# A change to a kernel

A Trainium2 kernel in raw Bass. Each change is traced through the code before it is run; then its result is given, and at the end why.

## The inputs

From the reference program:

~~~python
kernel_name = 'mk_decoder_postln_d2_seqx_r8_b56c59'
~~~

The reference program's inputs, by name, type and shape:

~~~text
x: float32 [16, 64, 128]
ctx_1024: float32 [16, 64, 128]
mask_Bx1x1xS2_ik0: int32 [16, 1, 1, 64]
L0_attn_wq: float32 [128, 128]
L0_attn_bq: float32 [128]
L0_attn_wk: float32 [128, 128]
L0_attn_bk: float32 [128]
L0_attn_wv: float32 [128, 128]
L0_attn_bv: float32 [128]
L0_attn_wp: float32 [128, 128]
L0_attn_bp: float32 [128]
L0_xattn_Wq: float32 [128, 128]
L0_xattn_bq: float32 [128]
L0_xattn_Wk: float32 [128, 128]
L0_xattn_bk: float32 [128]
L0_xattn_Wv: float32 [128, 128]
L0_xattn_bv: float32 [128]
L0_xattn_Wo: float32 [128, 128]
L0_xattn_bo: float32 [128]
L0_ffn_gate_w: float32 [8, 128]
L0_ffn_wg: float32 [8, 512, 128]
L0_ffn_wu: float32 [8, 512, 128]
L0_ffn_wd: float32 [8, 128, 512]
L1_attn_W_qkv: float32 [128, 3072]
L1_attn_W_out: float32 [1024, 128]
L1_xattn_Wq: float32 [128, 128]
L1_xattn_Wk: float32 [128, 128]
L1_xattn_Wv: float32 [128, 128]
L1_xattn_Wo: float32 [128, 128]
L1_ffn_W_fc: float32 [512, 128]
L1_ffn_ln_w: float32 [512]
L1_ffn_ln_b: float32 [512]
L1_ffn_W_proj: float32 [128, 512]
~~~

## The kernel

This version passes the check below. Parts that the changes do not touch are left out, as marked.

~~~python
from contextlib import ExitStack
import numpy as np
import concourse.bass as bass
from concourse import mybir
F32 = mybir.dt.float32
BF16 = mybir.dt.bfloat16
F32R = mybir.dt.float32r
I32 = mybir.dt.int32
U32 = mybir.dt.uint32
ALU = mybir.AluOpType
ACT = mybir.ActivationFunctionType
AX = mybir.AxisListType
P = 128
# ... lines 14 to 18 left out
PAIRS = HEADS // 2
EXPERTS, INNER = 8, 512
CH = INNER // P
BANK = 512
# ... lines 23 to 35 left out
def constants():
# ... lines 37 to 46 left out
    for col, fill in ((C_FILL0, -1e9), (C_FILL1, -1e12)):
        for j, part in enumerate(bf16_parts(fill * np.sqrt(DH))):
# ... lines 49 to 53 left out
def decoder_kernel(nc, A, out):
    with ExitStack() as ctx:
        def sb(name, shape, dt=F32):
            return ctx.enter_context(nc.sbuf_tensor(name, shape, dt))
        def sem(name):
            return ctx.enter_context(nc.semaphore(name))
        running = {}
        class Mark:
            def __init__(self, name, total=0):
                if name not in running:
                    running[name] = [sem(name), 0]
                self.sem, self.base = running[name]
                running[name][1] += total
            def at(self, n):
                return self.sem, self.base + n
        def bc(ap, axis, n):
            shape = list(ap.shape)
            shape.insert(axis, n)
            return ap.unsqueeze(axis).to_broadcast(shape)
        table = nc.inline_tensor(constants(), "shape_constants").ap()
        PS = ctx.enter_context(nc.psum_tensor("banks", [P, 8, BANK], F32))
        B_S, B_PT, B_Y, B_OX, B_K, B_Q = 0, 2, 4, 5, 6, 7
        cst = sb("cst", [P, C_END])
        X = sb("X", [P, NT, P])
        XR = sb("XR", [P, NT, P])
        XT = sb("XT", [P, NT * P])
        CT = sb("CT", [P, NT * P])
        WT = sb("WT", [P, 12, P])
        PR = sb("PR", [P, 2, HEADS * SEQ])
        PT = sb("PT", [P, 2, PAIRS, P])
        WQKV = sb("WQKV", [P, 3 * HEADS * DW])
        WOUT = sb("WOUT", [P, PAIRS, P])
        FCW = sb("FCW", [P, 2, CH, P])
        FCT = sb("FCT", [P, 2, CH, P])
        lnwb = sb("lnwb", [P, 2, CH])
        gw = sb("gw", [8, P])
        gwT = sb("gwT", [P, 8])
        qkb = sb("qkb", [P, 2, 2, 2])
        bvc = sb("bvc", [P, 2])
        rowb = sb("rowb", [P, 2, P])
        mk = sb("mk", [P, NT, SEQ])
        mrb = sb("mrb", [6, NT, SEQ], BF16)
        idb = sb("idb", [P, P], BF16)
        caus = sb("caus", [P, SEQ], BF16)
        fills = sb("fills", [6, 2, P], BF16)
        QS = sb("QS", [P, 3, 2, P])
        TMP = sb("TMP", [P, 2, 4, SEQ])
        TC = sb("TC", [P, 2, 4, SEQ])
        TS = sb("TS", [P, 2, 4, SEQ])
        KT = sb("KT", [P, 2, 2, SEQ])
        KB = sb("KB", [P, 2, 2, 8, SEQ])
        VB = sb("VB", [P, 3, PAIRS, 2, 2, DH + 1])
        mx = sb("mx", [P, 2, HEADS])
        rs = sb("rs", [P, 2, HEADS])
        ysb = sb("ysb", [P, 2, P])
        yT = sb("yT", [P, 2, P])
        R = sb("R", [P, 2, P])
        stats = sb("stats", [P, 2, 6])
        mv = sb("mv", [P, 2, 2])
        ve = sb("ve", [P, 2, 1])
        rstd = sb("rstd", [P, 2, 1])
        hst = sb("hst", [P, 2, 16])
        half = sb("half", [P, 1])
        lg = sb("lg", [P, NT, 8])
        top = sb("top", [P, NT, 8])
        topi = sb("topi", [P, NT, 8], U32)
        topf = sb("topf", [P, NT, 2])
        pk = sb("pk", [P, 4, NT])
        comb = sb("comb", [P, 2, NT, EXPERTS])
        gam = sb("gam", [P, 8])
        U = sb("U", [P, 10240])
        XS = sb("XS", [P, 2, NT * P], F32R)
        WS = sb("WS", [P, 2, 3, 2, BANK], F32R)
        HS = sb("HS", [P, 2, 2, CH, BANK], F32R)
        ident = cst[:, C_ID:C_ID + P]
        def region(start, size, pattern=None, **k):
            v = U[:, start:start + size]
            return v.rearrange(pattern, **k) if pattern else v
        RAWW = region(0, 1536, "p (w f) -> p w f", w=12)
        CTXR = region(1536, 1024, "p (t f) -> p t f", t=NT)
        mki = region(2560, 512).bitcast(I32).rearrange("p (t k) -> p t k", t=NT)
        mri = U[0:6, 3072:3584].bitcast(I32).rearrange("p (t k) -> p t k", t=NT)
# ... lines 136 to 141 stand in the diff
        YW = [XR, WT[:, 0:PAIRS, :]]
        FH = region(0, 1024, "p (n i) -> p n i", n=2)
        FN = region(1024, 1024, "p (n i) -> p n i", n=2)
        FT = region(2048, 1024, "p (n c t) -> p n c t", n=2, c=CH)
        s_cst = sem("cst_loaded")
        s_x = sem("x_loaded")
        s_ctx = sem("ctx_loaded")
        s_w0 = sem("first_weights_loaded")
        s_w = sem("later_weights_loaded")
        s_b = sem("biases_loaded")
        s_m = sem("masks_loaded")
        s_raw = [sem("expert_weights_loaded_%d" % n) for n in range(4)]
        s_wide = sem("wide_weights_loaded")
        s_fc = sem("ternary_weights_loaded")
        s_half = sem("minus_half_set")
        s_mk0 = sem("masks_started")
        s_mk = sem("masks_made")
        s_bf = sem("bf16_identity_made")
        s_bfc = sem("bf16_constants_made")
        s_z = sem("blocks_zeroed")
        s_wz = sem("wide_blocks_zeroed")
        s_tern = sem("ternary_weights_made")
        s_out = sem("output_stored")
        WNAMES = ["L0_attn_wq", "L0_attn_wk", "L0_attn_wv", "L0_attn_wp",
                  "L0_xattn_Wq", "L0_xattn_Wk", "L0_xattn_Wv", "L0_xattn_Wo",
                  "L1_xattn_Wq", "L1_xattn_Wk", "L1_xattn_Wv", "L1_xattn_Wo"]
        block = ctx.enter_context(nc.Block())
        class Transposes:
            def __init__(self, name, groups, banks):
                self.groups, self.banks = groups, banks
                self.mm, self.copied = sem(name + "_transposed"), [sem(name + "_copied_act"), sem(name + "_copied_dve")]
            def pe(self, pe, some=None):
                for g in some or range(len(self.groups)):
                    waits, blocks, _ = self.groups[g]
                    for s, v in waits:
                        pe.wait_ge(s, v)
                    last = g - len(self.banks)
                    if last >= 0:
                        pe.wait_ge(self.copied[last % 2], last // 2 + 1)
                    bank = self.banks[g % len(self.banks)]
                    for n, (src, k) in enumerate(blocks):
                        m = pe.transpose(PS[:, bank, n * P:n * P + k], src, ident[0:k, 0:k])
                    m.then_inc(self.mm, 1)
            def copies(self, eng, part, some=None):
                for g in some or range(len(self.groups)):
                    if g % 2 != part:
                        continue
                    _, blocks, dst = self.groups[g]
                    eng.wait_ge(self.mm, g + 1)
                    src = PS[:, self.banks[g % len(self.banks)], 0:sum(k for _, k in blocks)]
                    if part == 0:
                        eng.activation(dst, src, ACT.Copy).then_inc(self.copied[0], 1)
                    else:
                        eng.tensor_copy(dst, src).then_inc(self.copied[1], 1)
            def done(self, eng, n=None):
                n = len(self.groups) if n is None else n
                eng.wait_ge(self.copied[0], (n + 1) // 2)
                if n > 1:
                    eng.wait_ge(self.copied[1], n // 2)
        def x_group(g):
            return ([(s_cst, 16), (s_x, 16)], [(X[:, 4 * g + j, :], P) for j in range(4)], XT[:, BANK * g:BANK * (g + 1)])
        def w_group(g):
            return ([(s_w, 16 * 9)] if g else [(s_w0, 16 * 4)], [(RAWW[:, 4 * g + j, :], P) for j in range(4)],
                    WT[:, 4 * g:4 * g + 4, :].rearrange("p w f -> p (w f)"))
        def c_group(g):
            return ([(s_ctx, 16)], [(CTXR[:, 4 * g + j, :], P) for j in range(4)], CT[:, BANK * g:BANK * (g + 1)])
        first = Transposes("first", [x_group(0), w_group(0), x_group(1)], [0, 1, 2])
        later = Transposes("later", [c_group(0), c_group(1), w_group(1), w_group(2),
                                      ([], [(gw[:, :], 8)], gwT[:, :])], [3, 4, 5, 0])
        fct = Transposes("ternary", [([(s_tern, 1 + n)], [(FCW[:, n, c, :], P) for c in range(CH)],
                                      FCT[:, n, :, :].rearrange("p c f -> p (c f)")) for n in range(2)], [6, 7])
        class Norm:
            def __init__(self, name):
                self.r = Mark("residual_summed", 0 if name == "experts" else NT)
                self.st = Mark("stats_made", NT)
                self.mv = Mark("variance_made", NT)
                self.ve = Mark("eps_added", NT)
                self.rstd = Mark("rstd_made", NT)
                self.ln = Mark("normed", NT)
                self.xmm = Mark("x_transposed", NT)
                self.xev = Mark("xT_copied", NT)
                self.xr = Mark("bias_added", NT)
# ... lines 224 to 237 left out
        class Stage:
# ... lines 239 to 248 left out
            def x_pe(self, pe, job):
# ... lines 250 to 257 left out
                pe.transpose(PS[:, B_OX, 2 * P:3 * P], X[:, i, :], ident).then_inc(self.norm.xmm.sem, 1)
            def x_act(self, act, job):
                i = job.i
                act.wait_ge(*self.norm.xmm.at(i + 1))
                act.activation(XT[:, i * P:(i + 1) * P], PS[:, B_OX, 2 * P:3 * P], ACT.Copy).then_inc(self.norm.xev.sem, 1)
# ... lines 263 to 296 left out
            def t_pe(self, pe, job):
                i, n = job.i, job.n
                pe.wait_ge(*(self.pn if self.wide else self.exp).at(i + 1))
                for m in range(2):
                    if job.before:
                        pe.wait_ge(*job.before.pt_read(m))
                    for r in range(4 * m, 4 * m + 4):
                        t = pe.transpose(PS[:, B_PT + m, P * (r % 4):P * (r % 4 + 1)], PR[:, n % 2, P * r:P * (r + 1)], ident)
                    t.then_inc(self.t_mm.sem, 1)
            def pt_act(self, act, job):
# ... lines 307 to 309 left out
                for m in range(2):
                    act.wait_ge(*self.t_mm.at(2 * i + m + 1))
                    act.activation(PT[:, n % 2, 4 * m:4 * m + 4, :].rearrange("p r q -> p (r q)"),
                                   PS[:, B_PT + m, :], ACT.Copy).then_inc(self.pt.sem, 1)
# ... lines 314 to 319 left out
        class Narrow(Stage):
            def __init__(self, name, w, src, rope=False, bias=None, fill=None, row=None, next_row=None):
# ... lines 322 to 324 left out
                self.k_mm, self.q_mm, self.v_mm = Mark("k_projected", NT), Mark("q_projected", NT), Mark("v_projected", NT)
                self.tmpk, self.tmpq, self.cosd, self.shuf, self.sind = (
                    Mark("k_copied", r), Mark("q_copied", r), Mark("times_cos", r), Mark("pairs_swapped", r), Mark("times_sin", r))
                self.k_ready, self.q_ready, self.v_ready = Mark("k_ready", NT), Mark("q_ready", NT), Mark("v_ready", NT)
                self.kb, self.s_mm = Mark("k_blocks_made", 2 * NT), Mark("scored", NT)
                self.max, self.sub, self.exp = Mark("row_max_made", NT), Mark("max_subtracted", NT), Mark("exponentials_made", NT)
                self.t_mm, self.pt, self.pv = Mark("p_transposed", 2 * NT), Mark("pT_copied", 2 * NT), Mark("v_weighed", NT)
                self.rec, self.yn, self.y_mm = Mark("reciprocals_made", NT), Mark("y_normalized", NT), Mark("y_transposed", NT)
                self.yt, self.o_mm = Mark("yT_copied", NT), Mark("y_projected", NT)
# ... lines 334 to 386 left out
            def va_pe(self, pe, job):
# ... lines 388 to 395 left out
                for r in range(PAIRS):
                    m = pe.matmul(PS[:, B_Y, 36 * r:36 * r + 36], PT[:, n % 2, r, :],
# ... lines 398 to 401 left out
            def y_pe(self, pe, job):
# ... lines 403 to 408 left out
                pe.transpose(PS[:, B_OX, 0:P], ysb[:, n % 2, :], ident).then_inc(self.y_mm.sem, 1)
# ... lines 410 to 413 left out
            def qk_act(self, act, job):
# ... lines 415 to 430 left out
                for b in range(2):
                    rows = slice(64 * b, 64 * b + 64)
                    if ab is None:
                        m = act.activation(QS[rows, n % 3, :, 64 * b:64 * b + 64],
                                           PS[rows, B_Q, 0:P].rearrange("p (g q) -> p g q", g=2), ACT.Copy)
# ... lines 436 to 440 left out
            def v_act(self, act, job):
# ... lines 442 to 446 left out
                for a in range(2):
                    rows = slice(64 * a, 64 * a + 64)
                    m = act.activation(VB[rows, n % 3, :, :, a, 0:DH].rearrange("p r b d -> p b r d"),
                                       PS[rows, B_Y, 384:512].rearrange("p (b r d) -> p b r d", b=2, d=DH), ACT.Copy)
                m.then_inc(self.v_ready.sem, 1)
            def y_act(self, act, job):
                i, n = job.i, job.n
                act.wait_ge(*self.y_mm.at(i + 1))
                if i >= 2:
                    act.wait_ge(*self.o_mm.at(i - 1))
                if self.bias is None:
                    m = act.activation(yT[:, n % 2, :], PS[:, B_OX, 0:P], ACT.Copy)
# ... lines 459 to 499 left out
            def y_dve(self, dve, job):
# ... lines 501 to 508 left out
                if i >= 2:
                    dve.wait_ge(*self.y_mm.at(i - 1))
# ... lines 511 to 538 left out
        class Wide(Stage):
            wide = True
            def __init__(self, name):
                self.scale, self.row = float(DW) ** -0.5, None
                self.f_mm, self.f_act, self.f_dve = Mark("wide_projected"), Mark("wide_copied_act"), Mark("wide_copied_dve")
                self.s_mm = Mark("scored", NT)
                self.max, self.sub, self.exp = Mark("row_max_made", NT), Mark("max_subtracted", NT), Mark("exponentials_made", NT)
                self.sum, self.rec, self.pn = Mark("wide_summed", NT), Mark("reciprocals_made", NT), Mark("wide_p_normalized", NT)
                self.t_mm, self.pt, self.pv = Mark("p_transposed", 2 * NT), Mark("pT_copied", 2 * NT), Mark("v_weighed", 2 * NT)
                self.yt, self.o_mm = Mark("yT_copied", 2 * NT), Mark("y_projected", NT)
# ... lines 549 to 609 left out
            def weigh(self, pe, job, m):
# ... lines 611 to 622 left out
                for r in range(4 * m, 4 * m + 4):
                    for b in range(2):
                        t = pe.matmul(PS[:, B_Y, P * (r % 4) + 64 * b:P * (r % 4) + 64 * b + 64],
                                      VW[:, n % 3, b, r].rearrange("p a d -> p (a d)"),
                                      PT[:, n % 2, r, 64 * b:64 * b + 64], start=True, stop=True)
# ... lines 628 to 643 left out
            def copy(self, eng, part, o, s):
                return eng.activation(o, s, ACT.Copy) if part == 0 else eng.tensor_copy(o, s)
# ... lines 646 to 665 left out
            def ya_act(self, act, job, m=0):
# ... lines 667 to 670 left out
                act.activation(YW[n % 2][:, 4 * m:4 * m + 4, :].rearrange("p u q -> p (u q)"),
                               PS[:, B_Y, :], ACT.Copy).then_inc(self.yt.sem, 1)
# ... lines 673 to 688 left out
        class Ternary(Stage):
            def __init__(self, name):
                self.row = None
                self.abs, self.gsum, self.thr, self.low = (
                    Mark("magnitudes_summed"), Mark("magnitude_totals_made"), Mark("thresholds_made"), Mark("negatives_found"))
                self.h_mm, self.gelu, self.st, self.mv = (
                    Mark("hidden_projected"), Mark("gelu_made"), Mark("hidden_stats_made"), Mark("hidden_variance_made"))
                self.ve, self.rstd, self.n = Mark("hidden_eps_added"), Mark("hidden_rstd_made"), Mark("hidden_normed")
                self.t_mm, self.ht, self.o_mm = Mark("hidden_transposed"), Mark("hiddenT_copied"), Mark("ternary_projected")
# ... lines 698 to 764 left out
            def va_pe(self, pe, job):
# ... lines 766 to 771 left out
                for c in range(CH):
                    m = pe.transpose(PS[:, B_PT, P * c:P * (c + 1)], FN[:, i % 2, P * c:P * (c + 1)], ident)
                m.then_inc(self.t_mm.sem, 1)
            def ya_act(self, act, job):
# ... lines 776 to 779 left out
                for c in range(CH):
# ... lines 781 to 783 left out
            def o_pe(self, pe, job):
# ... lines 785 to 790 left out
                for c in range(CH):
                    m = pe.matmul(PS[:, B_OX, P:2 * P], FT[:, i % 2, c, :], FCT[:, 1, c, :], start=(c == 0), stop=(c == CH - 1))
# ... lines 793 to 842 left out
        def at(tiles, j):
            return tiles[j] if 0 <= j < len(tiles) else None
# ... lines 845 to 869 left out
                if v and not (v.stage.wide or (y and y.stage.wide)):
                    v.stage.va_pe(pe, v)
                if v:
                    v.stage.vb_pe(pe, v)
                x = at(tiles, j - 6)
                if x:
                    x.stage.x_pe(pe, x)
        def stream_act(act, tiles, extra):
            for j in range(len(tiles) + DEPTH):
                y = at(tiles, j - 5)
                if y:
                    y.stage.y_act(act, y)
                b, q, v = at(tiles, j), at(tiles, j - 1), at(tiles, j - 2)
                if q:
                    q.stage.qkw_copies(act, 0, q)
                if b:
                    b.stage.qk_act(act, b)
                if v:
                    v.stage.vw_copies(act, 0, v)
                    v.stage.v_act(act, v)
                extra(act, j)
                t = at(tiles, j - 3)
                if t:
                    t.stage.pt_act(act, t)
                w = at(tiles, j - 4)
                if w:
                    w.stage.ya_act(act, w)
                if v:
                    v.stage.exp_act(act, v)
                if w:
                    w.stage.yb_act(act, w)
                x = at(tiles, j - 6)
                if x:
                    x.stage.x_act(act, x)
        def stream_dve(dve, tiles, extra):
            for j in range(len(tiles) + DEPTH):
                y = at(tiles, j - 5)
                if y:
                    y.stage.y_dve(dve, y)
                x = at(tiles, j - 6)
                if x:
                    x.stage.ln_dve(dve, x)
                t = at(tiles, j - 3)
                if t:
                    t.stage.sum_dve(dve, t)
                v = at(tiles, j - 2)
                if v:
                    v.stage.max_dve(dve, v)
                if t and isinstance(t.stage, Ternary):
                    t.stage.hidden_dve(dve, t)
                b, q = at(tiles, j), at(tiles, j - 1)
                if q:
                    q.stage.qkw_copies(dve, 1, q)
                early = v and v.stage.wide
                if b and early:
                    b.stage.qk_dve(dve, b)
                if v:
                    v.stage.vw_copies(dve, 1, v)
                extra(dve, j)
                if y:
                    y.stage.r_dve(dve, y)
                if b and not early:
                    b.stage.qk_dve(dve, b)
        def stream_pool(pool, tiles):
            for j in range(len(tiles) + DEPTH):
                b = at(tiles, j - 1)
                if b:
                    b.stage.blocks_pool(pool, b)
                b = at(tiles, j)
                if b:
                    b.stage.cos_pool(pool, b)
                t = at(tiles, j - 3)
                if t:
                    t.stage.norm_pool(pool, t)
                    t.stage.hidden_pool(pool, t)
                y = at(tiles, j - 5)
                if y:
                    y.stage.rsqrt_pool(pool, y)
                x = at(tiles, j - 6)
                if x:
# ... lines 950 to 956 stand in the diff
                self.gate_mm, self.gate_read = Mark("logits_made"), Mark("logits_copied")
                self.top, self.topi = Mark("logits_sorted"), Mark("experts_ranked")
                self.diff, self.e2, self.den = Mark("logit_difference_made"), Mark("second_exponential_made"), Mark("pair_sum_made")
                self.p1, self.p2, self.oh, self.comb = (
                    Mark("first_weight_made"), Mark("second_weight_made"), Mark("choices_made"), Mark("expert_weights_made"))
                self.g_mm, self.u_mm, self.silu, self.mul = (
                    Mark("gates_projected"), Mark("ups_projected"), Mark("silu_made"), Mark("hidden_made"))
                self.d_mm, self.acc = Mark("downs_projected"), Mark("expert_added")
                self.w_mm, self.w_hi, self.w_lo = (
# ... lines 966 to 971 stand in the diff
                e, w = g // 3, g % 3
                if e >= 2:
                    eng.wait_ge(*(self.g_mm, self.u_mm, self.d_mm)[w].at(8 * (e - 1)))
            def weights_pe(self, pe, g):
                e = g // 3
                if g % 3 == 0:
                    pe.wait_ge(s_raw[e % 4], 48 * (e // 4 + 1))
                if g >= 2:
                    pe.wait_ge(*self.w_lo.at(g - 1))
                for c in range(CH):
                    m = pe.transpose(PS[:, 6 + g % 2, P * c:P * (c + 1)], RAW[:, e % 4, g % 3, P * c:P * (c + 1)], ident)
                m.then_inc(self.w_mm.sem, 1)
            def weights_act(self, act, g):
                act.wait_ge(*self.w_mm.at(g + 1))
                self.weights_free(act, g)
                act.activation(WS[:, g // 3 % 2, g % 3, 0, :], PS[:, 6 + g % 2, :], ACT.Copy).then_inc(self.w_hi.sem, 1)
            def weights_dve(self, dve, g):
                dve.wait_ge(*self.w_hi.at(g + 1))
                w = WS[:, g // 3 % 2, g % 3]
                dve.tensor_tensor(w[:, 1, :], PS[:, 6 + g % 2, :], w[:, 0, :], ALU.subtract).then_inc(self.w_lo.sem, 1)
            def later_weights(self, n):
                k, c = n // 4, n % 4
                if 2 <= k < 14 and k % 2 == 0 and c == 1:
                    return [3 * (k // 2 + 1), 3 * (k // 2 + 1) + 1]
                if 2 <= k < 14 and k % 2 == 1 and c == 2:
                    return [3 * (k // 2 + 1) + 2]
                return []
            def gate_up(self, pe, n):
                k, c = n // 4, n % 4
                e, h = k // 2, k % 2
                if c == 0 and h == 0:
                    pe.wait_ge(*self.w_lo.at(3 * e + 3))
                if n < 8:
                    pe.wait_ge(*self.x_lo.at(h + 1))
                if n >= 2:
                    pe.wait_ge(*self.silu.at(n - 1))
                    pe.wait_ge(*self.mul.at(n - 1))
                for bank, w, s in ((n % 2, 0, self.g_mm), (2 + n % 2, 1, self.u_mm)):
                    for q, (a, b) in enumerate(self.PARTS):
                        m = pe.matmul(PS[:, bank, :], WS[:, e % 2, w, a, P * c:P * (c + 1)], XS[:, b, BANK * h:BANK * (h + 1)],
# ... lines 1012 to 1028 stand in the diff
                    m = pe.matmul(PS[:, 6, 8 * t:8 * t + 8], XT[:, P * t:P * (t + 1)], gwT[:, :], start=True, stop=True)
                m.then_inc(self.gate_mm.sem, 1)
# ... lines 1031 to 1044 stand in the diff
                    if i >= 2:
                        pe.wait_ge(*self.norm.xev.at(i - 1))
                    pe.transpose(PS[:, i % 2, 0:P], X[:, i, :], ident).then_inc(self.norm.xmm.sem, 1)
                pe.wait_ge(*self.norm.xev.at(NT))
# ... lines 1049 to 1056 stand in the diff
                dve.wait_ge(*self.h_hi.at(n + 1))
                dve.tensor_tensor(HS[:, k % 2, 1, c, :], HF[:, n % 2, :], HS[:, k % 2, 0, c, :], ALU.subtract)\
                   .then_inc(self.h_lo.sem, 1)
            def act(self, act):
                act.wait_ge(*self.prev.xev.at(NT))
                for h in range(2):
                    act.activation(XS[:, 0, BANK * h:BANK * (h + 1)], XT[:, BANK * h:BANK * (h + 1)], ACT.Copy)\
                       .then_inc(self.x_hi.sem, 1)
                act.wait_ge(*self.diff.at(1))
                act.activation(pk[:, 1, :], pk[:, 0, :], ACT.Exp).then_inc(self.e2.sem, 1)
                for n in range(STEPS + 1):
                    if n < STEPS:
                        act.wait_ge(*self.g_mm.at(n + 1))
                        if n >= 2:
                            act.wait_ge(*self.mul.at(n - 1))
# ... lines 1072 to 1079 stand in the diff
                    act.activation(XT[:, i * P:(i + 1) * P], PS[:, i % 2, 0:P], ACT.Copy).then_inc(self.norm.xev.sem, 1)
            def route(self, dve):
                dve.wait_ge(*self.gate_mm.at(1))
                dve.tensor_copy(lg[:, :, :].rearrange("p t e -> p (t e)"), PS[:, 6, 0:8 * NT]).then_inc(self.gate_read.sem, 1)
                dve.wait_ge(*self.gate_read.at(1))
                for t in range(NT):
                    dve.max(top[:, t, :], lg[:, t, :]).then_inc(self.top.sem, 1)
                dve.wait_ge(*self.top.at(NT))
                dve.tensor_tensor(pk[:, 0, :], top[:, :, 1], top[:, :, 0], ALU.subtract).then_inc(self.diff.sem, 1)
                for h in range(2):
                    dve.wait_ge(*self.x_hi.at(h + 1))
                    x = slice(BANK * h, BANK * (h + 1))
                    dve.tensor_tensor(XS[:, 1, x], XT[:, x], XS[:, 0, x], ALU.subtract).then_inc(self.x_lo.sem, 1)
                for t in range(NT):
                    dve.max_index(topi[:, t, :], top[:, t, :], lg[:, t, :]).then_inc(self.topi.sem, 1)
                dve.wait_ge(*self.topi.at(NT))
                dve.tensor_copy(topf[:, :, :], topi[:, :, 0:2]).then_inc(self.topi.sem, 1)
                dve.wait_ge(*self.e2.at(1))
                dve.tensor_scalar(pk[:, 2, :], pk[:, 1, :], 1.0, None, ALU.add).then_inc(self.den.sem, 1)
                dve.wait_ge(*self.den.at(1))
                dve.reciprocal(pk[:, 2, :], pk[:, 2, :]).then_inc(self.p1.sem, 1)
                dve.wait_ge(*self.p1.at(1))
                dve.tensor_tensor(pk[:, 3, :], pk[:, 1, :], pk[:, 2, :], ALU.mult).then_inc(self.p2.sem, 1)
                dve.wait_ge(*self.p2.at(1))
                dve.wait_ge(*self.topi.at(NT + 1))
                for r in range(2):
                    dve.tensor_tensor(comb[:, r], bc(cst[:, C_IOTA:C_IOTA + 8], 1, NT), bc(topf[:, :, r], 2, 8),
                                      ALU.is_equal).then_inc(self.oh.sem, 1)
                dve.wait_ge(*self.oh.at(2))
                for r in range(2):
                    dve.tensor_tensor(comb[:, r], comb[:, r], bc(pk[:, 2 + r, :], 2, 8), ALU.mult).then_inc(self.oh.sem, 1)
                dve.wait_ge(*self.oh.at(4))
# ... lines 1112 to 1118 stand in the diff
                for j in range(4):
                    t = 4 * h + j
                    dve.scalar_tensor_tensor(XR[:, t, :], PS[:, 4 + k % 2, P * j:P * (j + 1)], comb[:, 0, t, e:e + 1],
                                             (X if e == 0 else XR)[:, t, :], ALU.mult, ALU.add).then_inc(self.acc.sem, 1)
            def dve(self, dve):
                self.route(dve)
                K = 2 * EXPERTS
                for n in range(STEPS + 1):
                    k, c = n // 4, n % 4
                    if n < STEPS:
                        dve.wait_ge(*self.silu.at(n + 1))
                        dve.wait_ge(*self.u_mm.at(n + 1))
                        if n >= 2:
                            dve.wait_ge(*self.h_lo.at(n - 1))
                        dve.tensor_tensor(HF[:, n % 2, :], PS[:, 2 + n % 2, :], SG[:, n % 2, :], ALU.mult).then_inc(self.mul.sem, 1)
                    if n >= 1:
                        self.hidden_low(dve, n - 1)
                    for g in self.later_weights(n):
                        self.weights_dve(dve, g)
                    if c == 1 and k >= 2:
                        self.accumulate(dve, k - 2)
                    if n == 50:
                        fc.magnitudes(dve)
                    if n == 60:
                        fc.quantize(dve)
                self.accumulate(dve, K - 2)
                self.accumulate(dve, K - 1)
                fct.copies(dve, 1)
                norm = self.norm
                dve.wait_ge(*self.acc.at(4 * K))
                for i in range(NT + 1):
                    if i < NT:
                        norm.stats(dve, i, XR[:, i, :])
                    if i >= 1:
                        norm.apply(dve, i - 1, XR[:, i - 1, :])
            def pool(self, pool):
                pool.wait_ge(*self.w_mm.at(3 * EXPERTS))
                pool.memset(VW, 0.0).then_inc(s_wz, 1)
                for i in range(NT):
                    self.norm.rsqrt(pool, i)
        a0 = Narrow("self0", 0, XT, rope=True, bias=0, row=0, next_row=1)
        a0.res, a0.input = Mark("first_residual_made"), None
        a1 = Narrow("cross0", 4, CT, bias=1, fill=0, row=1)
        a1.res, a1.input = a0.norm.xr, a0.norm
        moe = Experts(a1.norm)
        wide = Wide("wide")
        wide.input = moe.norm
        a2 = Narrow("cross1", 8, CT, fill=1)
        a2.input = wide.norm
        fc = Ternary("ternary")
        fc.input = a2.norm
        pre, post = stream_of(a0, a1), stream_of(wide, a2, fc)
        NB = 8 + 2 + 2
        DRAIN = len(pre)
        def pre_pe(pe, j):
            if j == 0:
                later.pe(pe)
            if j == DRAIN:
                for s in pre[-1].stage.qk_read(NT - 1):
                    pe.wait_ge(*s)
            if j >= DRAIN:
                moe.weights_pe(pe, j - DRAIN)
        def pre_act(act, j):
            if j == 0:
                later.copies(act, 0)
            if j >= DRAIN:
                moe.weights_act(act, j - DRAIN)
        def pre_dve(dve, j):
            if j == 0:
                later.copies(dve, 1)
            if j >= DRAIN:
                moe.weights_dve(dve, j - DRAIN)
        @block.sync
        def _(sp):
            def load(dst, src, s, **k):
                sp.dma_start(dst, src, **k).then_inc(s, 16)
            load(X[:, :, :], A["x"].rearrange("(t b) s f -> (b s) t f", b=2), s_x)
            load(cst[:, :], table, s_cst)
            for n in range(4):
                load(RAWW[:, n, :], A[WNAMES[n]], s_w0)
            for b, (names) in enumerate((("L0_attn_bq", "L0_attn_bk"), ("L0_xattn_bq", "L0_xattn_bk"))):
                for n, name in enumerate(names):
# ... lines 1201 to 1203 left out
            for n, name in enumerate(("L0_attn_bp", "L0_xattn_bo")):
                load(rowb[:, n, :], A[name].partition_broadcast(P), s_b)
            for n, name in enumerate(("L0_attn_bv", "L0_xattn_bv")):
# ... lines 1207 to 1216 left out
            def load_expert(e):
                for w, name in enumerate(("L0_ffn_wg", "L0_ffn_wu")):
                    load(RAW[:, e % 4, w].rearrange("p (c h) -> p c h", c=CH),
                         A[name][e].rearrange("(c i) h -> i c h", c=CH), s_raw[e % 4])
# ... lines 1221 to 1225 left out
            load(FCW[:, 0], A["L1_ffn_W_fc"].rearrange("(c i) f -> i c f", c=CH), s_fc)
            load(FCW[:, 1].rearrange("p c f -> p (c f)"), A["L1_ffn_W_proj"], s_fc)
            for n, name in enumerate(("L1_ffn_ln_w", "L1_ffn_ln_b")):
                load(lnwb[:, n, :], A[name].rearrange("(c p) -> p c", c=CH), s_fc, allow_slow_non_contiguous=True)
            for e in range(4, EXPERTS):
# ... lines 1231 to 1271 left out
        def _(dve):
            dve.wait_ge(s_cst, 16)
            dve.tensor_copy(idb[:, :], ident).then_inc(s_bf, 1)
# ... lines 1275 to 1303 left out
~~~

## The check

Each version is built for the chip and then run in the instruction-level simulator with its race detector on. The run must end, and the outputs must be finite and agree with the reference within bounds. A version can fail by a data race, a semaphore race, a deadlock, NaN or inf, wrong values, a read of memory that it has not written, or a refusal by the build. The simulator fills memory that was never written with NaN and refuses most reads of bytes that still belong to an earlier tile.

## Change 1, to the kernel above

~~~diff
--- before.py
+++ after.py
@@ -136,6 +136,7 @@
         RAW = region(4096, 6144, "p (n w i) -> p n w i", n=4, w=3)
         SG = PR[:, 0, :].rearrange("p (k t) -> p k t", k=2)
         HF = PR[:, 1, :].rearrange("p (k t) -> p k t", k=2)
+        YE = PT[:, 1].rearrange("p r q -> p (r q)")[:, 0:BANK]
         FA = PT[:, 0].rearrange("p (n c) q -> p n (c q)", n=2)
         QK = region(0, 4096, "p (n c u t) -> p n c u t", n=2, c=2, u=PAIRS)
         VW = region(4096, 6144, "p (n b u a d) -> p n b u a d", n=3, b=2, u=PAIRS, a=2)
@@ -950,7 +951,7 @@
                     x.stage.bias_pool(pool, x)
         def nothing(eng, j):
             pass
-        STEPS, LAG = 8 * EXPERTS, 5
+        STEPS, LAG = 8 * EXPERTS, 3
         class Experts:
             def __init__(self, prev):
                 self.prev = prev
@@ -966,6 +967,7 @@
                     Mark("expert_weights_transposed"), Mark("weights_high_made"), Mark("weights_low_made"))
                 self.x_hi, self.x_lo = Mark("x_high_made"), Mark("x_low_made")
                 self.h_hi, self.h_lo = Mark("hidden_high_made"), Mark("hidden_low_made")
+                self.y_cp, self.y_mm = Mark("expert_output_copied"), Mark("expert_output_transposed")
                 self.norm = Norm("experts")
             PARTS = ((0, 0), (0, 1), (1, 0))
             def weights_free(self, eng, g):
@@ -1012,17 +1014,24 @@
                                       start=(q == 0), stop=(q == 2))
                     m.then_inc(s.sem, 1)
             def down(self, pe, m):
-                k, t = m // 4, m % 4
-                if t == 0:
-                    pe.wait_ge(*self.h_lo.at(4 * k + 4))
-                    if k >= 2:
-                        pe.wait_ge(*self.acc.at(4 * (k - 1)))
-                o = PS[:, 4 + k % 2, P * t:P * (t + 1)]
-                for c in range(CH):
-                    for q, (a, b) in enumerate(self.PARTS):
-                        m = pe.matmul(o, HS[:, k % 2, a, c, P * t:P * (t + 1)], WS[:, k // 2 % 2, 2, b, P * c:P * (c + 1)],
-                                      start=(c == 0 and q == 0), stop=(c == CH - 1 and q == 2))
-                m.then_inc(self.d_mm.sem, 1)
+                k, c = m // 4, m % 4
+                pe.wait_ge(*self.h_lo.at(m + 1))
+                if c == 0 and k >= 2:
+                    pe.wait_ge(*self.acc.at(4 * (k - 1)))
+                for q, (a, b) in enumerate(self.PARTS):
+                    t = pe.matmul(PS[:, 4 + k % 2, :], WS[:, k // 2 % 2, 2, a, P * c:P * (c + 1)], HS[:, k % 2, b, c, :],
+                                  start=(c == 0 and q == 0), stop=(c == CH - 1 and q == 2))
+                t.then_inc(self.d_mm.sem, 1)
+            def turn_pe(self, pe, k):
+                pe.wait_ge(*self.y_cp.at(k + 1))
+                for t in range(4):
+                    m = pe.transpose(PS[:, 4 + k % 2, P * t:P * (t + 1)], YE[:, P * t:P * (t + 1)], ident)
+                m.then_inc(self.y_mm.sem, 1)
+            def turn_act(self, act, k):
+                act.wait_ge(*self.d_mm.at(4 * k + 4))
+                if k >= 1:
+                    act.wait_ge(*self.y_mm.at(k))
+                act.activation(YE, PS[:, 4 + k % 2, :], ACT.Copy).then_inc(self.y_cp.sem, 1)
             def pe(self, pe):
                 pe.wait_ge(*self.prev.xev.at(NT))
                 for t in range(NT):
@@ -1031,14 +1040,17 @@
                 for n in range(STEPS + LAG):
                     if n < STEPS:
                         self.gate_up(pe, n)
-                    if n >= LAG:
+                    if LAG <= n < STEPS + LAG:
                         self.down(pe, n - LAG)
+                    if n % 4 == 0 and n >= 8:
+                        self.turn_pe(pe, n // 4 - 2)
                     for g in self.later_weights(n):
                         if g == 6:
                             pe.wait_ge(*self.gate_read.at(1))
                         self.weights_pe(pe, g)
                     if n == 56:
                         fc.totals(pe, self.w_lo.at(3 * EXPERTS))
+                self.turn_pe(pe, 2 * EXPERTS - 1)
                 fct.pe(pe)
                 for i in range(NT):
                     pe.wait_ge(*self.norm.ln.at(i + 1))
@@ -1049,8 +1061,8 @@
             def hidden_high(self, act, n):
                 k, c = n // 4, n % 4
                 act.wait_ge(*self.mul.at(n + 1))
-                if k >= 2 and c == 0:
-                    act.wait_ge(*self.d_mm.at(4 * (k - 1)))
+                if k >= 2:
+                    act.wait_ge(*self.d_mm.at(n - 7))
                 act.activation(HS[:, k % 2, 0, c, :], HF[:, n % 2, :], ACT.Copy).then_inc(self.h_hi.sem, 1)
             def hidden_low(self, dve, n):
                 k, c = n // 4, n % 4
@@ -1072,8 +1084,11 @@
                         act.activation(SG[:, n % 2, :], PS[:, n % 2, :], ACT.Silu).then_inc(self.silu.sem, 1)
                     if n >= 1:
                         self.hidden_high(act, n - 1)
+                    if n % 4 == 3 and n >= 7:
+                        self.turn_act(act, n // 4 - 1)
                     for g in self.later_weights(n):
                         self.weights_act(act, g)
+                self.turn_act(act, 2 * EXPERTS - 1)
                 fct.copies(act, 0)
                 for i in range(NT):
                     act.wait_ge(*self.norm.xmm.at(i + 1))
@@ -1112,7 +1127,7 @@
                 dve.tensor_tensor(comb[:, 0], comb[:, 0], comb[:, 1], ALU.add).then_inc(self.comb.sem, 1)
                 dve.wait_ge(*self.comb.at(1))
             def accumulate(self, dve, k):
-                dve.wait_ge(*self.d_mm.at(4 * k + 4))
+                dve.wait_ge(*self.y_mm.at(k + 1))
                 e, h = k // 2, k % 2
                 if k >= 2:
                     dve.wait_ge(*self.acc.at(4 * (k - 1)))
~~~

### Trace

1. Hunks in order.
 - Adds `YE`, 512 fp32 columns of `PT[:, 1]`.
 - `LAG` goes from 5 to 3.
 - Adds semaphores `y_cp` and `y_mm`.
 - `down`: one hidden chunk c per step, operands swapped, whole bank 4+k%2, HS chunk c; it waits on `h_lo` per chunk.
 - `turn_pe` and `turn_act` are new: bank 4+k%2 to YE, then back as four transposes.
 - PE loop: `down` over 64 steps, turn at n%4==0 from n=8, last turn after the loop.
 - `hidden_high`: `d_mm.at(n - 7)` on every chunk.
 - ACT loop: turn at n%4==3 from n=7, last one after the loop.
 - `accumulate` waits on `y_mm` instead of `d_mm`.

2. Arithmetic of `down`. Formerly the stationary operand was HS[hidden, 128 tokens] and the moving one WS[hidden, 128 features], giving tokens by features. Now `WS[:, k // 2 % 2, 2, a, P*c:P*(c+1)]` is stationary and `HS[:, k % 2, b, c, :]` moves 512 tokens, so the bank holds features by 512 tokens. The parts (0,0), (0,1), (1,0) are symmetric, so the same three products are summed. Output is 512 fp32, exactly one bank of 2 KiB. Both operands are F32R, with the same 128-column and 512-column shapes that `gate_up` uses.

3. Orientation after the turn. `YE[:, P*t:P*(t+1)]` is features by tokens; its transpose is tokens by features at column P*t. `accumulate` reads `PS[:, 4 + k % 2, P * j:P * (j + 1)]` for tile 4h+j, so block j holds the right tokens. YE, ident and PS are all fp32, and ACT may read PSUM and write SBUF.

4. Does an interleaved instruction spoil the accumulation group, which now stays open for four steps? Start is set only at c=0, q=0. For k=1 the group runs from m=4 (PE n=7) to m=7 (n=10) in bank 5. Between them come gate/up in banks 0 to 3, turn_pe(0) at n=8 in bank 4, and weight transposes in 6 and 7 at n=9. The Trainium skill's PSUM page says a first matmul clears bits only in its own 2 KiB bank, so bank 5 keeps its bits. At n=56, `fc.totals` falls inside group 13 (bank 5). Its body is left out; the passed value `self.w_lo.at(3 * EXPERTS)` is the release of banks 6 and 7, and no printed line puts it in bank 5.

5. Bank 4+k%2, owner by owner. down(k) ends, d_mm=4k+4. turn_act(k) waits for `self.d_mm.at(4 * k + 4)` before reading. turn_pe(k) waits for `self.y_cp.at(k + 1)` before overwriting. DVE waits for `self.y_mm.at(k + 1)`. down(k+2) at c=0 waits for acc 4(k+1), which covers accumulate(k). For k=2: acc 4, the four increments of accumulate(0). While turn_act(k+1) reads the other bank, accumulate(k) may read this one; the banks differ. No two engines share a bank at once.

6. YE bytes. turn_act(k) for k>=1 waits for `self.y_mm.at(k)`, so turn_pe(k-1) has read them. Before k=0, PT slot 1 was read by PE in the pre stream; d_mm=4 comes from later matmuls, and the skill's TensorE page says matmuls complete in program order. The post stream's `pt_act` writes PT only after `t_mm`, behind turn_pe(15) on PE. FA, used by the ternary layer, is `PT[:, 0]`, disjoint. HF and SG lie in PR.

7. HS reuse. hidden_high(8) writes HS[0,0,0]; the earlier reader is down m=0, whose completion is d_mm=1, and n-7=1. For n=35: reader m=27, d_mm=28, matches. The last, n=63: m=55, count 56. The low half follows through `h_hi`. This fits only because each down step now reads one chunk, `HS[:, k % 2, b, c, :]`, which it does.

8. Does down(m) see its data? It waits for `self.h_lo.at(m + 1)`; h_lo m+1 means chunks 0..m, high and low. The down weights of expert e were awaited at gate_up(8e) through `w_lo.at(3 * e + 3)`, before down(8e) at n=8e+3. Reusing WS slot e%2 for w=2 waits for d_mm 8(e-1): still 8 increments per expert, all downs through e-2. Counts agree.

9. Deadlock, first trips. PE n=3: down(0) needs h_lo 1, from DVE n=1 and ACT n=1. ACT n=7: silu(7) needs gate_up(7), hidden_high(6) needs mul 7, and turn_act(0) needs d_mm 4, from down(3) at PE n=6. PE n=8: gate_up(8) needs silu 7 and mul 7; down(5); turn_pe(0) needs y_cp 1 from ACT n=7. DVE n=9: accumulate(0) needs y_mm 1 from PE n=8. PE n=11: down(8) needs acc 4 from DVE n=9. Each wait points backward.

10. Middle trip, general k. turn_act(k) sits at ACT 4k+7 and needs down(4k+3) at PE 4k+6 and turn_pe(k-1) at PE 4k+4. turn_pe(k) sits at PE 4k+8 and needs ACT 4k+7. Could PE be blocked before 4k+6 by that ACT step? gate_up(4k+6) needs silu(4k+4) and mul(4k+4), both earlier. Weights at n=8e-2 (w=2) need d_mm 8e-8, from down(8e-9) at PE 8e-6: also earlier. At n=9, PE's g=6 needs w_lo 5 and gate_read, both made before.

11. Tail. PE n=64: down(61), turn_pe(14), with y_cp 15 from ACT n=63, which needed d_mm 60 (PE 62). n=65 and 66 give down(62), down(63), then turn_pe(15). ACT n=64 does hidden_high(63), then turn_act(15), needing d_mm 64 and y_mm 15. DVE accumulates 0..13 in the loop (n=9..61), then 14 and 15. All 16 turns are made on both engines. `n >= 8` and `n >= 7` start both sequences at k=0, and `later_weights` is empty from n=56 on.

12. `fc.magnitudes` at DVE 50 and `fc.quantize` at DVE 60 against PE 56: PE reaches 56 needing DVE work up to about 54 and acc from DVE 53, which is accumulate(11) needing y_mm 12 at PE 52. DVE 60 needs only PE up to 60 or totals at 56. No cycle shows; the fc bodies are left out.

13. First use of banks 4 and 5 after the pre stream: down(0) now waits for h_lo 1 rather than 4. h_lo 1 follows on DVE all pre-stream work and `route`, and through h_hi all earlier ACT work, so readers of B_Y and B_OX are done. After the experts, PE waits for `norm.ln`, behind acc 64, and has already waited for y_cp 16.

14. Two extra semaphores, each incremented by one engine in order. The printed marks and sems total somewhat over a hundred distinct names, below the 256 on the core, of which some are reserved. The name `t` in `down` shadows nothing used later.

15. Weighing: no fault found. The riskiest new access is the transpose back into the bank ACT has just read; `pe.wait_ge(*self.y_cp.at(k + 1))` closes it, and `self.acc.at(4 * (k - 1))` guards its reuse. The remaining uncertainty is the unseen fc bodies. The version is forecast to pass.

Verdict before the run: it passes the check (chance of passing: 90 in 100).

### Result

The version passed the check.

## Why change 1 passed

A near version failed with a data race:

~~~text
PsumBankConflict: PSUM bank conflict (core 0): DVE READ(banks) and the earlier PE WRITE(banks) both use PSUM bank 5, partitions 0-31, and nothing orders them: the earlier instruction is PE instruction #1338 and engine DVE is only synchronized with PE instructions through #1334.
Prior Instruction I-5524 :  PE Matmult out=[dt.float32@banks_set+2944:[[4096, 128], [1, 128]]] in=[dt.float32@cst_set:[[722, 128], [1, 128]], dt.float32@PT_set+1408:[[2048, 128], [1, 128]]] start_tensor_calc=True stop_tensor_calc=True is_transpose=True tile_size=(128, 128) tile_position=(0, 0)  update:S[expert_output_transposed]++1
[cut]
~~~

From that version to this one:

~~~diff
--- before.py
+++ after.py
@@ -1038,5 +1038,5 @@
                     m = pe.matmul(PS[:, 6, 8 * t:8 * t + 8], XT[:, P * t:P * (t + 1)], gwT[:, :], start=True, stop=True)
                 m.then_inc(self.gate_mm.sem, 1)
-                for n in range(STEPS + LAG + 2):
+                for n in range(STEPS + LAG):
                     if n < STEPS:
                         self.gate_up(pe, n)
~~~

The delicate place is the end of the PE loop, where each expert output must be turned exactly once. With `STEPS` 64 and `LAG` 3, `for n in range(STEPS + LAG):` ends at n=66. The last n satisfying `n % 4 == 0 and n >= 8` is 64, which gives `turn_pe(14)`, and `self.turn_pe(pe, 2 * EXPERTS - 1)` after the loop makes turn 15 once.

In the near version `range(STEPS + LAG + 2)` reached n=68, so `turn_pe(15)` ran in the loop and again after it. The second call's `pe.wait_ge(*self.y_cp.at(k + 1))` was already met at 16, so it rewrote bank 5 while DVE, released by the first call's `y_mm` 16, read it in `accumulate`.

The message fits. PE #1338 is four instructions after #1334, one turn of four transposes. Its offsets are bank 5, column 384 (2944 = 5·512 + 384) and `YE` column 384 (1408 = 1024 + 384), the last block of a turn.

The deciding rule comes from the message and the Trainium skill's PSUM page: two engines on one bank and quadrant must be ordered. In the passing code, `y_mm` orders each turn before its read, and `self.acc.at(4 * (k - 1))` orders each read before the bank's reuse by `down`. Turns 14 and 15 have no later `down`.

On a chip. No chip run of this version is shown, and a pass in the simulator leaves that open.

The trace in hindsight. The forecast was right. Step 11 decided it: it ran the tail to n=66, placed `turn_pe(14)` at n=64 and `turn_pe(15)` after the loop, and found 16 turns. Step 5 gave the order of owners for banks 4 and 5. The pass settles, for the simulator, the open doubts about the `fc` bodies in steps 4 and 12, which rested on left-out lines, and the semaphore total of step 14, which was an estimate. Step 15 named the write back into the bank as the riskiest access, the same access that the near version made once too often.

To carry over. When a pipelined loop gains a periodic step plus a trailing call after the loop, list the last indices at which the step fires and check that the trailing call does not repeat one, since a repeated call finds its wait already met.
